# A change to a kernel

A Trainium2 kernel in raw Bass. Each change is traced through the code before it is run; then its result is given, and at the end why.

## The inputs

From the reference program:

~~~python
kernel_name = 'mk_conv_seq_d1_conv_nhwc192_e599f2'
_drawn_inputs = setup_inputs
def setup_inputs(seed: int = 0):
    np.random.seed(seed)
    _w = jnp.asarray
    def _rec_inputs():
        import jax
        import jax.numpy as jnp
        _gk = jax.random.key(seed)
        x = 7.572e-06 + 1 * jax.random.normal(jax.random.fold_in(_gk, 1), (16, 56, 56, 192), jnp.float32)
        return x
    x = _rec_inputs()
    def _L0_conv_setup():
        import jax, jax.numpy as jnp
        import numpy as np
        WS = 7
        SHIFT = 3
        NH = 6
        def layernorm(x, w, b, eps=1e-05):
            mu = jnp.mean(x, axis=-1, keepdims=True)
            var = jnp.var(x, axis=-1, keepdims=True)
            return (x - mu) * jax.lax.rsqrt(var + eps) * w + b
        key = jax.random.key(seed)
        ks = jax.random.split(key, 8)
        B, H, W, C = (16, 56, 56, 192)
        hid = 4 * C
        s = lambda k, shape, fan: jax.random.normal(k, shape, jnp.float32) * fan ** (-0.5)
        return {'x': jax.random.normal(ks[0], (B, H, W, C), jnp.float32), 'ln1_w': jnp.ones((C,), jnp.float32), 'ln1_b': jnp.zeros((C,), jnp.float32), 'qkv_w': s(ks[1], (C, 3 * C), C), 'qkv_b': jnp.zeros((3 * C,), jnp.float32), 'proj_w': s(ks[2], (C, C), C), 'proj_b': jnp.zeros((C,), jnp.float32), 'ln2_w': jnp.ones((C,), jnp.float32), 'ln2_b': jnp.zeros((C,), jnp.float32), 'mlp_w1': s(ks[3], (C, hid), C), 'mlp_b1': jnp.zeros((hid,), jnp.float32), 'mlp_w2': s(ks[4], (hid, C), hid), 'mlp_b2': jnp.zeros((C,), jnp.float32)}
    _L0_conv_all = _L0_conv_setup()
    _L0_conv_in = {k: v for k, v in _L0_conv_all.items() if k in ('ln1_w', 'ln1_b', 'qkv_w', 'qkv_b', 'proj_w', 'proj_b', 'ln2_w', 'ln2_b', 'mlp_w1', 'mlp_b1', 'mlp_w2', 'mlp_b2', )}
    del _L0_conv_all
    return {
        "x": x,
        "L0_conv_ln1_w": _L0_conv_in["ln1_w"],
        "L0_conv_ln1_b": _L0_conv_in["ln1_b"],
        "L0_conv_qkv_w": _L0_conv_in["qkv_w"],
        "L0_conv_qkv_b": _L0_conv_in["qkv_b"],
        "L0_conv_proj_w": _L0_conv_in["proj_w"],
        "L0_conv_proj_b": _L0_conv_in["proj_b"],
        "L0_conv_ln2_w": _L0_conv_in["ln2_w"],
        "L0_conv_ln2_b": _L0_conv_in["ln2_b"],
        "L0_conv_mlp_w1": _L0_conv_in["mlp_w1"],
        "L0_conv_mlp_b1": _L0_conv_in["mlp_b1"],
        "L0_conv_mlp_w2": _L0_conv_in["mlp_w2"],
        "L0_conv_mlp_b2": _L0_conv_in["mlp_b2"],
    }
def setup_inputs(seed=0):
    import zlib
    import numpy as np
    out = dict(_drawn_inputs(seed))
    spreads = {'L0_conv_ln1_w': (1.0, 0.2),
     'L0_conv_ln1_b': (0.0, 0.1),
     'L0_conv_qkv_b': (0.0, 0.1),
     'L0_conv_proj_b': (0.0, 0.1),
     'L0_conv_ln2_w': (1.0, 0.2),
     'L0_conv_ln2_b': (0.0, 0.1),
     'L0_conv_mlp_b1': (0.0, 0.1),
     'L0_conv_mlp_b2': (0.0, 0.1)}
    factors = {}
    for name, (base, spread) in spreads.items():
        noise = np.random.default_rng([zlib.crc32(name.encode()), seed]).standard_normal(out[name].shape)
        drawn = base * np.exp(spread * noise) if base else spread * noise
        out[name] = jnp.asarray(drawn.astype(out[name].dtype))
    for name, factor in factors.items():
        out[name] = (out[name] * factor).astype(out[name].dtype)
    return out
~~~

## The kernel

This version passes the check below. Parts that the changes do not touch are left out, as marked.

~~~python
from contextlib import ExitStack
import numpy as np
import concourse.bass as bass
from concourse import mybir
ALU = mybir.AluOpType
ACT = mybir.ActivationFunctionType
AX = mybir.AxisListType
F32 = mybir.dt.float32
F32R = mybir.dt.float32r
IMAGES, SIDE, C = 16, 56, 192
WS, SHIFT, HEADS = 7, 3, 6
HD = C // HEADS
TOK = WS * WS
ROWS_W = SIDE // WS
GROUPS = IMAGES * ROWS_W
WIN = ROWS_W
PAIRS = WIN // 2
WIDE = 64
PAIR = WIDE + TOK
COLS = WIN * WIDE
M = WIN * TOK
TAIL = WIDE - TOK
BLOCKS = 4
PART = M // BLOCKS
HID = 4 * C
KC = HID // 128
A, B = 128, C - 128
SCALE = float(HD) ** -0.5
EPS = 1e-5
MOVES = 5
PROB_BLOCKS = ((0, 0), (0, 1), (4, 1), (1, 0), (1, 1), (5, 1), (2, 0), (2, 1), (4, 0), (3, 0), (3, 1), (5, 0))
TILES = 2 * HEADS
def swin_kernel(nc, x, ln1_w, ln1_b, qkv_w, qkv_b, proj_w, proj_b, ln2_w, ln2_b, mlp_w1, mlp_b1, mlp_w2,
                mlp_b2, out):
    with ExitStack() as ctx:
        def sb(name, shape, dt=F32):
            return ctx.enter_context(nc.sbuf_tensor(name, shape, dt))
        def sem(name):
            return ctx.enter_context(nc.semaphore(name))
        ident = sb("ident", [128, 128])
        raw_qkv = sb("raw_qkv", [128, 2, 3 * C])
        raw_proj = sb("raw_proj", [128, 2, C])
        raw_w1 = sb("raw_w1", [128, 2, HID])
        w2 = sb("w2", [128, KC, C])
        w2h = sb("w2h", [128, KC, A], F32R)
        w2l = sb("w2l", [128, KC, A], F32R)
        w2s = sb("w2s", [128, KC, 2 * B], F32R)
        wqkv = sb("wqkv", [128, 4, 3 * C], F32R)
        wproj = sb("wproj", [128, 4, C], F32R)
        w1 = sb("w1", [128, 4, HID], F32R)
        lnw = sb("lnw", [128, 2, 2])
        lnb = sb("lnb", [128, 2, 2])
        bias = sb("bias", [128, 5 + KC])
        biasf = sb("biasf", [128, 5 + KC])
        projb = sb("projb", [PART, C])
        projbv = sb("projbv", [PART, C])
        b2 = sb("b2", [128, 2])
        mhalf = sb("mhalf", [PART, BLOCKS])
        eps = sb("eps", [PART, BLOCKS])
        xin = sb("xin", [PART, 2, BLOCKS, C])
        xb = sb("xb", [PART, 2, BLOCKS, C])
        st1 = sb("st1", [PART, BLOCKS, 6])
        mv1 = sb("mv1", [PART, BLOCKS, 2])
# ... lines 64 to 98 left out
        ps = ctx.enter_context(nc.psum_tensor("ps", [128, 8, 512], F32))
        QK = (7, 1, 6)
        V = 2
        S = (4, 5, 0, 1)
        T2 = 6
        H = (4, 5, 2, 3, 7, 6)
        Y = (4, 5)
        TY = (2, 3)
        T1 = 0
        TP = (4, 2)
        PV = 2
        PROJ = (2, 3)
        OFFSETS = (4, 7)
        PROJ_OFFSET = 3
        Q_CUT = M // 2 + TAIL
        ln1_loaded = sem("ln1_loaded")
        consts_loaded = sem("consts_loaded")
        weight_loaded = [sem(f"{w}_loaded") for w in ("qkv", "proj", "w1", "w2")]
        ident_ready = sem("ident_ready")
        w_hi = sem("w_hi")
        w_lo = sem("w_lo")
        bias_mm = sem("bias_mm")
        bias_ready = sem("bias_ready")
        projb_mm = sem("projb_mm")
        projb_ready = sem("projb_ready")
# ... lines 124 to 163 left out
        def wait(eng, s, per_group, group, k):
            v = group * per_group + k
            if not isinstance(v, int) or v > 0:
                eng.wait_ge(s, v)
        def span(p):
            return slice(PART * p, PART * (p + 1))
        def spaced(cols):
            return cols.rearrange("p (w t) -> p w t", t=WIDE)[:, :, 0:TOK]
        def packed(cols):
            return cols.rearrange("p (w t) -> p w t", t=TOK)
        def in_windows(cols):
            return cols.rearrange("p (w r c) -> p w r c", w=WIN, c=WS)
        def in_rows(cols):
            return cols.rearrange("p (r w c) -> p w r c", r=WS, w=WIN)
        def blocks_of(cols, odd):
            return cols.rearrange("p (h e t) -> p h e t", e=2, t=PART)[:, :, odd, :]
        def stacked(cols):
            return cols.rearrange("p (h t) -> p h t", t=PART)
        def by_window_parity(cols):
            return cols.rearrange("p (u w c) -> p w u c", w=2, c=WS)
        def outputs(part):
            return ps[:, PV:PV + 2, part * M // 2:(part + 1) * M // 2].rearrange("p w (u c) -> p w u c", c=WS)
        def half_of(t, half):
            return t[:, TILES * half:TILES * (half + 1)]
# ... lines 188 to 199 left out
        def iterations(eng, body, last=GROUPS - 4):
# ... lines 201 to 207 left out
        def attends(i):
            return not isinstance(i, int) or i < GROUPS
        def feeds(i):
            return not isinstance(i, int) or i > 0
        def more(i):
            return not isinstance(i, int) or i < GROUPS - 1
        def normalise(eng, i, half):
            wait(eng, p_rcp, 2, i, half + 1)
            eng.tensor_tensor(half_of(prob, half)[:, :, 0:TOK], half_of(prob, half)[:, :, 0:TOK],
                              half_of(rcp, half).unsqueeze(2).broadcast_to([128, TILES, TOK]), ALU.mult)\
               .then_inc(p_norm[half], 1)
        def qkv_pieces(raw, w):
            qk = raw[:, 0:2 * C].rearrange("p (a n) -> p a n", n=C)
            yield qk[:, :, 0:A], w[:, 0:2 * A].rearrange("p (a n) -> p a n", n=A)
            yield qk[:, :, A:C], w[:, 2 * A:2 * C].rearrange("p (a n) -> p a n", n=B)
            yield raw[:, 2 * C:3 * C], w[:, 2 * C:3 * C]
        QKV, PROJ_W, W1, W2 = range(4)
        LOADS = (4, 2, 4, 1)
        NLN1, NCONST = 7, 5 + KC
        Q0, K0, V0, QK1, V1, HID0 = range(6)
        block = ctx.enter_context(nc.Block())
        @block.sync
        def _(sp):
            def small(dst, v, lo, shape, loaded):
                sp.dma_start(dst, bass.AP(v.tensor, v.offset + lo, shape)).then_inc(loaded, 16)
            def load_norm(dst, v, loaded):
                small(dst[:, 0:1], v, 0, [[1, A], [1, 1]], loaded)
                small(dst[:, 1:2], v, A, [[0, 2], [1, B], [1, 1]], loaded)
            def load_x(g_row, win_row, parity):
                for p0, np_, blocks, off, ap in moves(g_row, win_row):
                    sp.dma_start(xin[p0:p0 + np_, parity, blocks, :], bass.AP(x.tensor, off, ap))\
                      .then_inc(x_loaded[parity], 16)
            def load_weight(n, raw, w):
                sp.dma_start(raw[:, 0, :], w[0:A, :]).then_inc(weight_loaded[n], 16)
                cols = w.shape[1]
                sp.dma_start(raw[:, 1, :], bass.AP(w.tensor, w.offset + A * cols, [[0, 2], [cols, B], [1, cols]]))\
                  .then_inc(weight_loaded[n], 16)
            load_x(0, 0, 0)
            load_weight(QKV, raw_qkv, qkv_w)
            load_norm(lnw[:, 0, :], ln1_w, weight_loaded[QKV])
            load_norm(lnb[:, 0, :], ln1_b, ln1_loaded)
            for col, lo in ((Q0, 0), (K0, C), (V0, 2 * C)):
                small(bias[:, col:col + 1], qkv_b, lo, [[1, A], [1, 1]], ln1_loaded)
            small(bias[:, QK1:QK1 + 1], qkv_b, A, [[C, 2], [1, B], [1, 1]], ln1_loaded)
            small(bias[0:B, V1:V1 + 1], qkv_b, 2 * C + A, [[1, B], [1, 1]], ln1_loaded)
            small(projb[:, :], proj_b, 0, [[0, PART], [1, C]], consts_loaded)
            load_x(0, 1, 1)
            load_weight(PROJ_W, raw_proj, proj_w)
            load_weight(W1, raw_w1, mlp_w1)
            load_norm(lnw[:, 1, :], ln2_w, weight_loaded[W1])
            load_norm(lnb[:, 1, :], ln2_b, consts_loaded)
            for k in range(KC):
                small(bias[:, HID0 + k:HID0 + k + 1], mlp_b1, 128 * k, [[1, 128], [1, 1]], consts_loaded)
            small(b2[:, 0:1], mlp_b2, 0, [[1, A], [1, 1]], consts_loaded)
            small(b2[:, 1:2], mlp_b2, A, [[0, 2], [1, B], [1, 1]], consts_loaded)
            sp.dma_start(w2[:, :, :], mlp_w2.rearrange("(k p) n -> p k n", p=128))\
              .then_inc(weight_loaded[W2], 16)
            def body(i, parity):
                if not isinstance(i, int) or i < GROUPS - 2:
                    nxt = i + 2
                    wait(sp, z1_done, 1, i, 1)
                    wait(sp, xb_done, 1, i, 1)
                    load_x(nxt // ROWS_W, nxt % ROWS_W, parity)
                if feeds(i):
                    prev = i - 1
                    wait(sp, yo_done, 2, prev, 2)
                    for p0, np_, blocks, off, ap in moves(prev // ROWS_W, prev % ROWS_W):
                        sp.dma_start(bass.AP(out.tensor, off, ap), yo[p0:p0 + np_, 1 - parity, blocks, :])\
                          .then_inc(stored[1 - parity], 16)
            iterations(sp, body)
            sp.wait_ge(stored[0], 16 * MOVES * (GROUPS // 2))
            sp.wait_ge(stored[1], 16 * MOVES * (GROUPS // 2))
        @block.gpsimd
        def _(pool):
            pool.memset(ident[:, :], 0.0).then_inc(ident_ready, 1)
            pool.wait_ge(ident_ready, 1)
            pool.affine_select(out=ident[:, :], in_=ident[:, :], compare_op=ALU.not_equal, fill=1.0, base=0,
# ... lines 285 to 299 left out
            def rstd(mv, ve, rs, mv_done, ve_done, rs_done, grp, used):
                wait(pool, mv_done, 1, grp, 1)
                wait(pool, used, 1, grp - 1, 1)
                pool.tensor_tensor(ve[:, :], mv[:, :, 1], eps[:, :], ALU.add).then_inc(ve_done, 1)
                wait(pool, ve_done, 1, grp, 1)
                pool.tensor_tensor(rs[:, :], ve[:, :], mhalf[:, :], ALU.pow).then_inc(rs_done, 1)
# ... lines 306 to 313 left out
            def gelu_parts(prev):
                wait(pool, y_done, 1, prev - 1, 1)
                for m in range(KC):
                    wait(pool, gh_done, KC, prev, m + 1)
                    pool.tensor_tensor(gl[:, m, :], g[:, m, :], gh[:, m, :].bitcast(F32), ALU.subtract)\
                        .then_inc(gl_done, 1)
# ... lines 320 to 324 left out
            def body(i, parity):
                if more(i):
                    wait(pool, z2_done, 1, i - 1, 1)
                    add_proj_bias(i + 1, 1 - parity)
                if attends(i):
                    normalise(pool, i, 0)
                if feeds(i):
                    gelu_parts(i - 1)
                if attends(i):
                    if more(i + 1):
                        rstd(mv1, ve1, rs1, mv1_done, ve1_done, rs1_done, i + 2, z1_done)
                if more(i):
                    pad_windows(i + 1)
                if attends(i):
                    rstd(mv2, ve2, rs2, mv2_done, ve2_done, rs2_done, i, z2_done)
            iterations(pool, body)
        @block.vector
        def _(dve):
# ... lines 343 to 351 left out
            def norm_apply(src, mv, rs, pieces, grp, mv_done, rs_done, z_done):
                wait(dve, rs_done, 1, grp, 1)
                wait(dve, mv_done, 1, grp, 1)
                for z, p, features in pieces:
                    last = dve.tensor_scalar(z, src[:, p, features], mv[:, p, 0:1], rs[:, p:p + 1],
                                             ALU.subtract, ALU.mult)
                last.then_inc(z_done, 1)
            def low_parts1(grp):
                wait(dve, zh1_done, 2, grp, 1)
                dve.tensor_tensor(in_windows(zl1c[:, :]), in_rows(ps[:, T1, 0:M]), in_windows(zh1c[:, 0, :]).bitcast(F32),
                                  ALU.subtract).then_inc(zl1_done, 1)
                wait(dve, zh1_done, 2, grp, 2)
                dve.tensor_tensor(in_windows(zh1c[0:64, 1, :]), in_rows(ps[64:128, T1 + 1, 0:M]),
                                  in_windows(zh1c[64:128, 1, :]).bitcast(F32), ALU.subtract).then_inc(zl1_done, 1)
# ... lines 366 to 369 left out
            def low_narrow2(grp):
                for odd in range(2):
                    hi, lo = slice(64 * odd, 64 * odd + 64), slice(64 - 64 * odd, 128 - 64 * odd)
                    wait(dve, zh2_done, 3, grp, 2 + odd)
                    last = dve.tensor_tensor(blocks_of(zh2[lo, 1, :], odd), stacked(ps[hi, T2 + 1, 0:M // 2]),
                                             blocks_of(zh2[hi, 1, :], odd).bitcast(F32), ALU.subtract)
                last.then_inc(zl2_done, 1)
            def queries_45(grp):
                wait(dve, qk_done, 3, grp, 1)
                for r, src in ((slice(64, 128), slice(0, M // 2)), (slice(0, 64), slice(M // 2, M))):
                    last = dve.tensor_scalar(qB[r, 0:M // 2], ps[0:64, QK[2], src], biasf[0:64, QK1:QK1 + 1], None, ALU.add)
                last.then_inc(qb_ready, 1)
            def stats1(grp, parity):
                wait(dve, x_loaded[parity], 16 * MOVES, grp // 2, 16 * MOVES)
                wait(dve, z1_done, 1, grp - 1, 1)
                norm_stats(xin[:, parity, :, :], st1, mv1, bn1, mv1_done, grp)
            def apply1(grp, parity):
                wait(dve, t1_done, 1, grp - 1, 1)
                pieces = [(z1[:, p, :], p, slice(0, C)) for p in range(BLOCKS)]
                norm_apply(xin[:, parity, :, :], mv1, rs1, pieces, grp, mv1_done, rs1_done, z1_done)
            def offset_bias(n, tiles):
                dve.wait_ge(bias_mm, n + 1)
                for p, cols in tiles:
                    last = dve.tensor_tensor(biasf[0:p, cols], ps[0:p, OFFSETS[n], cols], bias[0:p, cols], ALU.add)
                last.then_inc(bias_ready, 1)
            def low_weight(n, pieces):
                dve.wait_ge(w_hi, n + 1)
                for lo, raw, hi, weight in pieces:
                    if weight is None:
                        last = dve.tensor_tensor(lo, raw, hi.bitcast(F32), ALU.subtract)
                    else:
                        last = dve.scalar_tensor_tensor(lo, raw, weight, hi.bitcast(F32), ALU.mult, ALU.subtract)
                last.then_inc(w_lo, 1)
            stats1(0, 0)
            apply1(0, 0)
            low_weight(QKV, [(lo, raw, hi, lnw[:, 0, part:part + 1]) for part in range(2)
                             for (raw, lo), (_, hi) in zip(qkv_pieces(raw_qkv[:, part, :], wqkv[:, 2 * part + 1, :]),
                                                           qkv_pieces(raw_qkv[:, part, :], wqkv[:, 2 * part, :]))])
            low_parts1(0)
            dve.wait_ge(ln1_loaded, 16 * NLN1)
            offset_bias(0, ((128, slice(Q0, QK1 + 1)), (B, slice(V1, V1 + 1))))
            dve.wait_ge(bias_ready, 1)
            queries_45(0)
            stats1(1, 1)
            low_weight(PROJ_W, [(wproj[:, 2 * part + 1, :], raw_proj[:, part, :], wproj[:, 2 * part, :], None)
                                for part in range(2)])
            dve.wait_ge(consts_loaded, 16 * NCONST)
            dve.wait_ge(projb_mm, 1)
            dve.tensor_tensor(projbv[:, :], ps[0:PART, PROJ_OFFSET, 0:C], projb[:, :], ALU.add).then_inc(projb_ready, 1)
            def low_mlp_weights():
                low_weight(W1, [(w1[:, 2 * part + 1, :], raw_w1[:, part, :], w1[:, 2 * part, :], lnw[:, 1, part:part + 1])
                                for part in range(2)])
                low_weight(W2, [(w2l[:, :, :], w2[:, :, 0:A], w2h[:, :, :], None),
                                (w2s[:, :, B:2 * B], w2[:, :, A:C], w2s[:, :, 0:B], None)])
            def scores(i, part):
                slots = slice(TILES * part, TILES * (part + 1))
                src = ps[:, S[2 * part]:S[2 * part] + 2, 0:TILES // 2 * TOK]
                if part == 0:
                    wait(dve, pt_done, 2, i - 1, 2)
                    wait(dve, s_done, 1, i, 1)
                src = src.rearrange("p r (q k) -> p r q k", k=TOK)
                peak, p = mx[:, slots], prob[:, slots, 0:TOK]
                dve.tensor_reduce(peak, src, AX.X, ALU.max).then_inc(smax, 1)
                wait(dve, smax, 2, i, part + 1)
                dve.tensor_tensor(p.rearrange("p (r q) k -> p r q k", r=2), src,
                                  peak.rearrange("p (r q) -> p r q", r=2).unsqueeze(3)
                                      .broadcast_to([128, 2, TILES // 2, TOK]), ALU.subtract).then_inc(s_sub, 1)
            def residual(i, parity, half):
                wait(dve, proj_done, 2, i, half + 1)
                dve.tensor_tensor(x2[:, parity, 2 * half:2 * half + 2, :],
                                  ps[0:PART, PROJ[half], :].rearrange("p (q n) -> p q n", n=256)[:, :, 0:C],
                                  xb[:, parity, 2 * half:2 * half + 2, :], ALU.add).then_inc(x2_done, 1)
            def result(prev, parity):
                wait(dve, stored[parity], 16 * MOVES, prev // 2, 0)
                for part, features in enumerate((slice(0, A), slice(A, C))):
                    n = features.stop - features.start
                    wait(dve, ty_done, 2, prev, part + 1)
                    dve.tensor_tensor(yo[:, parity, :, features],
                                      ps[0:PART, TY[part], 0:BLOCKS * n].rearrange("p (q n) -> p q n", n=n),
                                      x2[:, parity, :, features], ALU.add).then_inc(yo_done, 1)
            def narrow_result(prev):
                wait(dve, yn_ready, 1, prev, 1)
                for odd in range(2):
                    last = dve.tensor_tensor(stacked(yTb[64 * odd:64 * odd + 64, :]), blocks_of(ps[0:B, Y[1], 0:M], odd),
                                             blocks_of(yn[:, :], odd), ALU.add)
                last.then_inc(yTb_ready, 1)
            def row_sums(i, half):
                wait(dve, p_exp, 2, i, half + 1)
                dve.tensor_reduce(half_of(psum_row, half), half_of(prob, half)[:, :, 0:TOK], AX.X, ALU.add)\
                   .then_inc(p_sum, 1)
                wait(dve, p_sum, 2, i, half + 1)
                dve.reciprocal(half_of(rcp, half), half_of(psum_row, half)).then_inc(p_rcp, 1)
            def body(i, parity):
                prev = i - 1
                if attends(i):
                    scores(i, 0)
                if feeds(i):
                    low_wide2(prev)
                if attends(i):
                    scores(i, 1)
                if feeds(i):
                    low_narrow2(prev)
                if not feeds(i):
                    dve.wait_ge(consts_loaded, 16 * NCONST)
                    offset_bias(1, ((128, slice(HID0, HID0 + KC)),))
                if attends(i):
                    row_sums(i, 0)
                    row_sums(i, 1)
                    normalise(dve, i, 1)
                if more(i):
                    apply1(i + 1, 1 - parity)
                if more(i + 1) and attends(i):
                    stats1(i + 2, parity)
                if attends(i):
                    wait(dve, oh_ready, 2, i, 2)
                    dve.tensor_tensor(by_window_parity(ol[:, :]), outputs(0), by_window_parity(oh[:, 0, :]).bitcast(F32),
                                      ALU.subtract).then_inc(ol_ready, 1)
                    dve.tensor_tensor(by_window_parity(oh[64:128, 1, :]), outputs(1)[0:64],
                                      by_window_parity(oh[0:64, 1, :]).bitcast(F32), ALU.subtract).then_inc(ol_ready, 1)
                if more(i):
                    low_parts1(i + 1)
                if not feeds(i):
                    low_mlp_weights()
                if attends(i):
                    wait(dve, xb_done, 1, i, 1)
                    wait(dve, yo_done, 2, i - 2, 2)
                    wait(dve, z2_done, 1, i - 1, 1)
                    for half in range(2):
                        residual(i, parity, half)
                    wait(dve, x2_done, 2, i, 2)
                    norm_stats(x2[:, parity, :, :], st2, mv2, bn2, mv2_done, i)
                    if more(i):
                        queries_45(i + 1)
                if feeds(i):
                    narrow_result(prev)
                if attends(i):
                    z2_pieces = []
                    for h in range(BLOCKS // 2):
                        z2_pieces += [(z2[:, h, 0:C], 2 * h, slice(0, C)), (z2[:, h, C:C + B], 2 * h + 1, slice(A, C)),
                                      (z2[:, h, C + B:2 * C], 2 * h + 1, slice(0, A))]
                    wait(dve, t2_done, 1, i - 1, 1)
                    norm_apply(x2[:, parity, :, :], mv2, rs2, z2_pieces, i, mv2_done, rs2_done, z2_done)
                if feeds(i):
                    result(prev, 1 - parity)
            iterations(dve, body)
        @block.scalar
        def _(act):
            def high_parts1(grp):
                wait(act, t1_done, 1, grp, 1)
                act.activation(in_windows(zh1c[:, 0, :]), in_rows(ps[:, T1, 0:M]), ACT.Copy).then_inc(zh1_done, 1)
                act.activation(in_windows(zh1c[64:128, 1, :]), in_rows(ps[64:128, T1 + 1, 0:M]), ACT.Copy)\
                   .then_inc(zh1_done, 1)
# ... lines 522 to 528 left out
            def keys_45(grp):
                wait(act, s_done, 1, grp - 1, 1)
                wait(act, qk_done, 3, grp, 1)
                for r, src in ((slice(64, 128), slice(0, M // 2)), (slice(0, 64), slice(M // 2, M))):
                    act.activation(kB[r, :], ps[64:128, QK[2], src], ACT.Identity, bias=biasf[64:128, QK1:QK1 + 1])
# ... lines 534 to 540 left out
            def values(i):
                wait(act, v_done, 1, i, 1)
                wait(act, pv_done, 1, i - 1, 1)
                act.activation(vt[:, :, :], ps[0:PAIR + 1, V:V + 2, :].rearrange("p b (q n) -> p (b q) n", n=256)[:, :, 0:C],
                               ACT.Copy).then_inc(v_ready, 1)
            def gelu(prev, m):
                wait(act, h_done, KC, prev, m + 1)
                act.activation(g[:, m, :], ps[:, H[m], 0:M], ACT.Gelu, bias=biasf[:, HID0 + m:HID0 + m + 1])\
                   .then_inc(g_done, 1)
            def high_gelu(prev, m):
                wait(act, g_done, KC, prev, m + 1)
                act.activation(gh[:, m, :], g[:, m, :], ACT.Copy).then_inc(gh_done, 1)
            def exponential(i, half):
                wait(act, s_sub, 2, i, half + 1)
                scores = half_of(prob, half)[:, :, 0:TOK]
                act.activation(scores, scores, ACT.Exp, scale=SCALE).then_inc(p_exp, 1)
            def narrow_result(prev):
                wait(act, y_done, 1, prev, 1)
                wait(act, yTb_ready, 1, prev - 1, 1)
                act.activation(yn[:, :], ps[B:2 * B, Y[1], 0:M], ACT.Identity, bias=b2[B:2 * B, 1:2]).then_inc(yn_ready, 1)
            def wide_result(prev):
                wait(act, ty_done, 2, prev - 1, 2)
                act.activation(yT[:, :], ps[:, Y[0], 0:M], ACT.Identity, bias=b2[:, 0:1]).then_inc(yT_ready, 1)
            def high_weight(n, pieces):
                act.wait_ge(weight_loaded[n], 16 * LOADS[n])
                for hi, raw, weight in pieces:
                    last = act.activation(hi, raw, ACT.Copy, scale=weight)
                last.then_inc(w_hi, 1)
            def high_mlp_weights():
                high_weight(W1, [(w1[:, 2 * part, :], raw_w1[:, part, :], lnw[:, 1, part:part + 1]) for part in range(2)])
                high_weight(W2, [(w2h[:, :, :], w2[:, :, 0:A], 1.0), (w2s[:, :, 0:B], w2[:, :, A:C], 1.0)])
            high_weight(QKV, [(hi, raw, lnw[:, 0, part:part + 1]) for part in range(2)
                              for raw, hi in qkv_pieces(raw_qkv[:, part, :], wqkv[:, 2 * part, :])])
            high_parts1(0)
            act.wait_ge(bias_ready, 1)
            keys_45(0)
            heads_0123(0)
            high_weight(PROJ_W, [(wproj[:, 2 * part, :], raw_proj[:, part, :], 1.0) for part in range(2)])
            act.wait_ge(pads_ready, 2)
            def body(i, parity):
                prev = i - 1
                if feeds(i):
                    wait(act, h_done, KC, prev - 1, KC)
                    high_parts2(prev)
                if attends(i):
                    exponential(i, 0)
                    values(i)
                    exponential(i, 1)
                if feeds(i):
                    wait(act, spare_done, 2, prev - 1, 2)
                    act.activation(spare[:, :], ident[0:1, 0:1], ACT.Gelu).then_inc(spare_done, 1)
                    for m in range(4):
                        gelu(prev, m)
                    high_gelu(prev, 0)
                    high_gelu(prev, 1)
                if attends(i):
                    wait(act, pv_done, 1, i - 1, 1)
                    for half in range(2):
                        wait(act, pt_done, 2, i, half + 1)
                        act.activation(half_of(pt, half).rearrange("p (r s) q -> p r s q", r=2),
                                       ps[:, TP[half]:TP[half] + 2, 0:384]
                                       .rearrange("p r (s t) -> p r s t", t=64)[:, :, :, 0:TOK],
                                       ACT.Copy).then_inc(pt_ready, 1)
                if feeds(i):
                    high_gelu(prev, 2)
                    gelu(prev, 4)
                    gelu(prev, 5)
                    for m in range(3, KC):
                        high_gelu(prev, m)
                if attends(i):
                    wait(act, proj_done, 2, i - 1, 2)
                    wait(act, pv_done, 1, i, 1)
                    act.activation(by_window_parity(oh[:, 0, :]), outputs(0), ACT.Copy).then_inc(oh_ready, 1)
                    act.activation(by_window_parity(oh[0:64, 1, :]), outputs(1)[0:64], ACT.Copy).then_inc(oh_ready, 1)
                if more(i):
                    wait(act, zpad_done, 1, i, 1)
                    high_parts1(i + 1)
                if feeds(i):
                    wait(act, spare_done, 2, prev, 1)
                    act.activation(spare[:, :], ident[0:1, 0:1], ACT.Exp).then_inc(spare_done, 1)
                    narrow_result(prev)
                    wide_result(prev)
                else:
                    high_mlp_weights()
                    act.wait_ge(bias_ready, 2)
                if more(i):
                    keys_45(i + 1)
                    heads_0123(i + 1)
            iterations(act, body)
        @block.tensor
        def _(pe):
            def transposes1():
                for p in range(BLOCKS):
                    for part in range(2):
                        last = pe.transpose(ps[:, T1 + part, span(p)], z1[:, p, 64 * part:64 * part + 128],
                                            ident[0:PART, 0:PART])
                last.then_inc(t1_done, 1)
            def transposes2():
                for p in range(BLOCKS):
                    a0 = (C + B) * (p % 2)
                    pe.transpose(ps[:, T2, span(p)], z2[:, p // 2, a0:a0 + A], ident[0:PART, 0:PART])
                for h in range(BLOCKS // 2):
                    last = pe.transpose(ps[:, T2 + 1, span(h)], z2[:, h, A:A + 2 * B], ident[0:PART, 0:PART])
                last.then_inc(t2_done, 1)
            def offsets(n, raw, tiles):
                for col, p0, c0, m in tiles:
                    dst = ps[p0:p0 + m, OFFSETS[n], col:col + 1]
                    pe.matmul(dst, raw[:, 0, c0:c0 + m], lnb[:, n, 0:1], start=True, stop=False)
                    last = pe.matmul(dst, raw[0:64, 1, c0:c0 + m], lnb[0:64, n, 1:2], start=False, stop=True)
                last.then_inc(bias_mm, 1)
            def proj_offset():
                dst = ps[0:PART, PROJ_OFFSET, 0:C]
                pe.matmul(dst, biasf[:, V0:V0 + 1].broadcast_to([A, PART]), raw_proj[:, 0, :], start=True, stop=False)
                pe.matmul(dst, biasf[0:B, V1:V1 + 1].broadcast_to([B, PART]), raw_proj[0:B, 1, :], start=False, stop=True)\
                  .then_inc(projb_mm, 1)
            def project(dst, zh, zl, w, cols, tokens=None, passes=range(5), waits={}):
                operands = ((zh[:, 0, :], 0), (zh[:, 0, :], 1), (zl[:, :], 0), (zh[:, 1, :], 2), (zh[:, 1, :], 3))
                for n in passes:
# ... lines 659 to 666 left out
                return last
            def qk(i, tiles):
                wait(pe, zh1_done, 2, i, 2)
                wait(pe, zl1_done, 2, i, 2)
                for t in tiles:
                    project(ps[:, QK[t], 0:M], zh1c, zl1c, wqkv, lambda w, part: w[:, part, 128 * t:128 * t + 128])\
                        .then_inc(qk_done, 1)
# ... lines 674 to 682 left out
            def s(i):
                def scores(bank, q, k, row, first, pair, at):
                    for e in range(2):
                        c0 = (first + 2 * e + pair) * TOK
                        last = pe.matmul(ps[64 * e:64 * e + 64, bank, at * TOK:at * TOK + TOK], q[row:row + 32, c0:c0 + WIDE],
                                         k[row:row + 32, c0:c0 + TOK], start=True, stop=True)
                    return last
# ... lines 690 to 719 left out
            def mlp2(prev, high, low):
                wide, narrow = ps[:, Y[0], 0:M], ps[:, Y[1], 0:M]
                for k in high:
                    if k == 0 and attends(prev + 1):
                        wait(pe, pt_ready, 2, prev + 1, 1)
                    wait(pe, gh_done, KC, prev, k + 1)
                    pe.matmul(wide, w2h[:, k, :], gh[:, k, :], start=(k == 0), stop=False)
                    pe.matmul(wide, w2l[:, k, :], gh[:, k, :], start=False, stop=False)
                    pe.matmul(narrow, w2s[:, k, :], gh[:, k, :], start=(k == 0), stop=False)
                for k in low:
                    wait(pe, gl_done, KC, prev, k + 1)
                    pe.matmul(wide, w2h[:, k, :], gl[:, k, :], start=False, stop=(k == KC - 1))
                    last = pe.matmul(narrow, w2s[:, k, :], gl[:, k, :], start=False, stop=(k == KC - 1))
# ... lines 733 to 745 left out
            def turn_probs(i):
                wait(pe, v_ready, 1, i, 1)
                for half in range(2):
                    wait(pe, p_norm[half], 1, i, 1)
                    if feeds(i):
                        wait(pe, g_done, KC, i - 1, 2 * half + 2)
                    for n in range(TILES // 2):
                        b = TILES // 2 * half + n
# ... lines 754 to 773 left out
            def proj(i):
                if isinstance(i, int) and i == 0:
                    pe.wait_ge(w_lo, PROJ_W + 1)
                wait(pe, ol_ready, 2, i, 2)
                for p in range(BLOCKS):
                    last = project(ps[0:PART, PROJ[p // 2], 256 * (p % 2):256 * (p % 2) + C], oh, ol, wproj,
                                   lambda w, part: w[:, part, :], tokens=span(p))
                    if p % 2:
                        last.then_inc(proj_done, 1)
            pe.wait_ge(ident_ready, 2)
            wait(pe, z1_done, 1, 0, 1)
            transposes1()
            pe.wait_ge(weight_loaded[QKV], 16 * LOADS[QKV])
            pe.wait_ge(ln1_loaded, 16 * NLN1)
            offsets(0, raw_qkv, ((Q0, 0, 0, A), (K0, 0, C, A), (V0, 0, 2 * C, A), (QK1, 0, A, B),
                                 (QK1, B, C + A, B), (V1, 0, 2 * C + A, B)))
            pe.wait_ge(pads_ready, 1)
            pe.wait_ge(w_lo, QKV + 1)
            qk(0, (2,))
            qk(0, (1, 0))
            pe.wait_ge(weight_loaded[PROJ_W], 16 * LOADS[PROJ_W])
            pe.wait_ge(bias_ready, 1)
            proj_offset()
            pe.wait_ge(pads_ready, 2)
            pe.wait_ge(projb_ready, 1)
            def body(i, parity):
                prev = i - 1
                if attends(i):
                    s(i)
                if feeds(i):
                    wait(pe, z2_done, 1, prev, 1)
                    wait(pe, x2_done, 2, prev, 2)
                    transposes2()
                if attends(i):
                    v(i)
                if feeds(i):
                    if isinstance(prev, int) and prev == 0:
                        pe.wait_ge(weight_loaded[W2], 16 * LOADS[W2])
                        pe.wait_ge(w_lo, W2 + 1)
                    mlp1(prev)
                else:
                    pe.wait_ge(weight_loaded[W1], 16 * LOADS[W1])
                    pe.wait_ge(consts_loaded, 16 * NCONST)
                    offsets(1, raw_w1, [(HID0 + k, 0, 128 * k, 128) for k in range(KC)])
                    pe.wait_ge(bias_ready, 2)
                if attends(i):
                    turn_probs(i)
                if more(i):
                    wait(pe, z1_done, 1, i + 1, 1)
                    wait(pe, s_sub, 2, i, 2)
                    transposes1()
                if feeds(i):
                    mlp2(prev, (0, 1), (0, 1))
                if attends(i):
                    pv(i)
                if feeds(i):
                    mlp2(prev, (2, 3), (2, 3))
                    mlp2(prev, (4,), ())
                if attends(i):
                    proj(i)
                if feeds(i):
                    mlp2(prev, (5,), (4, 5))
                if more(i):
                    qk(i + 1, (2,))
                    qk(i + 1, (1, 0))
                if feeds(i):
                    turn_result(prev)
            iterations(pe, body)
_INS = ["x"] + ["L0_conv_" + n for n in ("ln1_w", "ln1_b", "qkv_w", "qkv_b", "proj_w", "proj_b", "ln2_w", "ln2_b",
                                         "mlp_w1", "mlp_b1", "mlp_w2", "mlp_b2")]
def kernel(**inputs):
    import concourse.bacc as bacc
# ... lines 846 to 848 left out
    for name in _INS:
        a = np.ascontiguousarray(inputs[name])
        arrays[f"in_{name}"] = a
        args.append(nc.dram_tensor(f"in_{name}", a.shape, mybir.dt.from_np(a.dtype), kind="ExternalInput").ap())
    out = nc.dram_tensor("out", (IMAGES, SIDE, SIDE, C), F32, kind="ExternalOutput").ap()
# ... lines 854 to 857 left out
~~~

## The check

Each version is built for the chip and then run in the instruction-level simulator with its race detector on. The run must end, and the outputs must be finite and agree with the reference within bounds. A version can fail by a data race, a semaphore race, a deadlock, NaN or inf, wrong values, a read of memory that it has not written, or a refusal by the build. The simulator fills memory that was never written with NaN and refuses most reads of bytes that still belong to an earlier tile. The race detector takes semaphore waits and drains, with what follows from them, as order. Queue order serves between TensorE's matmuls and transposes, except in the row-tile case below; on another engine it does not order a compute instruction's write after an earlier compute instruction's read, whatever the distance. It also counts as data races, when nothing orders them, two engines on one PSUM bank and 32-partition quadrant, reads included; two matmuls from different row tiles of one tiling mode into one bank and quadrant; and two Pool instructions in which different Q7 cores both read or both write the same 16 partitions, the cores being counted from each operand's start partition. A wait on an engine's compute instruction covers its earlier compute instructions. Most reads of SBUF or PSUM bytes last written under another tensor's name are refused, padding included.

## Change 1, to the kernel above

~~~diff
--- before.py
+++ after.py
@@ -25,6 +25,7 @@
 HID = 4 * C
 KC = HID // 128
 A, B = 128, C - 128
+VECS1, VECS2 = 9, 6 + KC
 SCALE = float(HD) ** -0.5
 EPS = 1e-5
 MOVES = 5
@@ -48,13 +49,16 @@
         wqkv = sb("wqkv", [128, 4, 3 * C], F32R)
         wproj = sb("wproj", [128, 4, C], F32R)
         w1 = sb("w1", [128, 4, HID], F32R)
-        lnw = sb("lnw", [128, 2, 2])
-        lnb = sb("lnb", [128, 2, 2])
-        bias = sb("bias", [128, 5 + KC])
+        rows1 = sb("rows1", [VECS1, 128])
+        rows2 = sb("rows2", [VECS2, 128])
+        cols1 = sb("cols1", [128, VECS1])
+        cols2 = sb("cols2", [128, VECS2])
+        lnw = (cols1[:, 0:2], cols2[:, 0:2])
+        lnb = (cols1[:, 2:4], cols2[:, 2:4])
+        bias1, bias2, b2 = cols1[:, 4:9], cols2[:, 4:4 + KC], cols2[:, 4 + KC:6 + KC]
         biasf = sb("biasf", [128, 5 + KC])
         projb = sb("projb", [PART, C])
         projbv = sb("projbv", [PART, C])
-        b2 = sb("b2", [128, 2])
         mhalf = sb("mhalf", [PART, BLOCKS])
         eps = sb("eps", [PART, BLOCKS])
         xin = sb("xin", [PART, 2, BLOCKS, C])
@@ -111,8 +115,11 @@
         OFFSETS = (4, 7)
         PROJ_OFFSET = 3
         Q_CUT = M // 2 + TAIL
-        ln1_loaded = sem("ln1_loaded")
-        consts_loaded = sem("consts_loaded")
+        rows1_loaded = sem("rows1_loaded")
+        rows2_loaded = sem("rows2_loaded")
+        projb_loaded = sem("projb_loaded")
+        cols_mm = sem("cols_mm")
+        cols_ready = sem("cols_ready")
         weight_loaded = [sem(f"{w}_loaded") for w in ("qkv", "proj", "w1", "w2")]
         ident_ready = sem("ident_ready")
         w_hi = sem("w_hi")
@@ -222,46 +229,33 @@
             yield qk[:, :, A:C], w[:, 2 * A:2 * C].rearrange("p (a n) -> p a n", n=B)
             yield raw[:, 2 * C:3 * C], w[:, 2 * C:3 * C]
         QKV, PROJ_W, W1, W2 = range(4)
-        LOADS = (4, 2, 4, 1)
-        NLN1, NCONST = 7, 5 + KC
+        LOADS = (2, 2, 2, 1)
+        NROWS1, NROWS2 = 7, 7
+        VEC_BANK = 6
         Q0, K0, V0, QK1, V1, HID0 = range(6)
         block = ctx.enter_context(nc.Block())
         @block.sync
         def _(sp):
-            def small(dst, v, lo, shape, loaded):
+            def row(dst, v, lo, shape, loaded):
                 sp.dma_start(dst, bass.AP(v.tensor, v.offset + lo, shape)).then_inc(loaded, 16)
-            def load_norm(dst, v, loaded):
-                small(dst[:, 0:1], v, 0, [[1, A], [1, 1]], loaded)
-                small(dst[:, 1:2], v, A, [[0, 2], [1, B], [1, 1]], loaded)
+            def split_row(dst, at, v, loaded):
+                row(dst[at:at + 1, :], v, 0, [[A, 1], [1, A]], loaded)
+                row(dst[at + 1:at + 2, :].rearrange("o (r n) -> o r n", r=2), v, A, [[B, 1], [0, 2], [1, B]], loaded)
             def load_x(g_row, win_row, parity):
                 for p0, np_, blocks, off, ap in moves(g_row, win_row):
                     sp.dma_start(xin[p0:p0 + np_, parity, blocks, :], bass.AP(x.tensor, off, ap))\
                       .then_inc(x_loaded[parity], 16)
-            def load_weight(n, raw, w):
-                sp.dma_start(raw[:, 0, :], w[0:A, :]).then_inc(weight_loaded[n], 16)
-                cols = w.shape[1]
-                sp.dma_start(raw[:, 1, :], bass.AP(w.tensor, w.offset + A * cols, [[0, 2], [cols, B], [1, cols]]))\
-                  .then_inc(weight_loaded[n], 16)
             load_x(0, 0, 0)
-            load_weight(QKV, raw_qkv, qkv_w)
-            load_norm(lnw[:, 0, :], ln1_w, weight_loaded[QKV])
-            load_norm(lnb[:, 0, :], ln1_b, ln1_loaded)
-            for col, lo in ((Q0, 0), (K0, C), (V0, 2 * C)):
-                small(bias[:, col:col + 1], qkv_b, lo, [[1, A], [1, 1]], ln1_loaded)
-            small(bias[:, QK1:QK1 + 1], qkv_b, A, [[C, 2], [1, B], [1, 1]], ln1_loaded)
-            small(bias[0:B, V1:V1 + 1], qkv_b, 2 * C + A, [[1, B], [1, 1]], ln1_loaded)
-            small(projb[:, :], proj_b, 0, [[0, PART], [1, C]], consts_loaded)
+            split_row(rows1, 2, ln1_b, rows1_loaded)
+            row(rows1[4:7, :], qkv_b, 0, [[C, 3], [1, A]], rows1_loaded)
+            row(rows1[7:8, :].rearrange("o (r n) -> o r n", r=2), qkv_b, A, [[B, 1], [C, 2], [1, B]], rows1_loaded)
+            row(rows1[8:9, :].rearrange("o (r n) -> o r n", r=2), qkv_b, 2 * C + A, [[B, 1], [0, 2], [1, B]], rows1_loaded)
+            row(projb[:, :], proj_b, 0, [[0, PART], [1, C]], projb_loaded)
+            split_row(rows2, 0, ln2_w, rows2_loaded)
+            split_row(rows2, 2, ln2_b, rows2_loaded)
+            row(rows2[4:4 + KC, :], mlp_b1, 0, [[128, KC], [1, 128]], rows2_loaded)
+            split_row(rows2, 4 + KC, mlp_b2, rows2_loaded)
             load_x(0, 1, 1)
-            load_weight(PROJ_W, raw_proj, proj_w)
-            load_weight(W1, raw_w1, mlp_w1)
-            load_norm(lnw[:, 1, :], ln2_w, weight_loaded[W1])
-            load_norm(lnb[:, 1, :], ln2_b, consts_loaded)
-            for k in range(KC):
-                small(bias[:, HID0 + k:HID0 + k + 1], mlp_b1, 128 * k, [[1, 128], [1, 1]], consts_loaded)
-            small(b2[:, 0:1], mlp_b2, 0, [[1, A], [1, 1]], consts_loaded)
-            small(b2[:, 1:2], mlp_b2, A, [[0, 2], [1, B], [1, 1]], consts_loaded)
-            sp.dma_start(w2[:, :, :], mlp_w2.rearrange("(k p) n -> p k n", p=128))\
-              .then_inc(weight_loaded[W2], 16)
             def body(i, parity):
                 if not isinstance(i, int) or i < GROUPS - 2:
                     nxt = i + 2
@@ -387,10 +381,13 @@
                 wait(dve, t1_done, 1, grp - 1, 1)
                 pieces = [(z1[:, p, :], p, slice(0, C)) for p in range(BLOCKS)]
                 norm_apply(xin[:, parity, :, :], mv1, rs1, pieces, grp, mv1_done, rs1_done, z1_done)
-            def offset_bias(n, tiles):
+            def columns(n, dst, at):
+                dve.wait_ge(cols_mm, n + 1)
+                dve.tensor_copy(dst[:, :], ps[:, VEC_BANK, at:at + dst.shape[1]]).then_inc(cols_ready, 1)
+            def offset_bias(n, added, tiles):
                 dve.wait_ge(bias_mm, n + 1)
-                for p, cols in tiles:
-                    last = dve.tensor_tensor(biasf[0:p, cols], ps[0:p, OFFSETS[n], cols], bias[0:p, cols], ALU.add)
+                for p, lo, hi, at in tiles:
+                    last = dve.tensor_tensor(biasf[0:p, lo:hi], ps[0:p, OFFSETS[n], lo:hi], added[0:p, at:at + hi - lo], ALU.add)
                 last.then_inc(bias_ready, 1)
             def low_weight(n, pieces):
                 dve.wait_ge(w_hi, n + 1)
@@ -400,24 +397,25 @@
                     else:
                         last = dve.scalar_tensor_tensor(lo, raw, weight, hi.bitcast(F32), ALU.mult, ALU.subtract)
                 last.then_inc(w_lo, 1)
+            columns(0, cols1, 0)
             stats1(0, 0)
+            columns(1, cols2, VECS1)
             apply1(0, 0)
-            low_weight(QKV, [(lo, raw, hi, lnw[:, 0, part:part + 1]) for part in range(2)
+            low_weight(QKV, [(lo, raw, hi, lnw[0][:, part:part + 1]) for part in range(2)
                              for (raw, lo), (_, hi) in zip(qkv_pieces(raw_qkv[:, part, :], wqkv[:, 2 * part + 1, :]),
                                                            qkv_pieces(raw_qkv[:, part, :], wqkv[:, 2 * part, :]))])
             low_parts1(0)
-            dve.wait_ge(ln1_loaded, 16 * NLN1)
-            offset_bias(0, ((128, slice(Q0, QK1 + 1)), (B, slice(V1, V1 + 1))))
+            offset_bias(0, bias1, ((128, Q0, QK1 + 1, 0), (B, V1, V1 + 1, V1)))
             dve.wait_ge(bias_ready, 1)
             queries_45(0)
             stats1(1, 1)
             low_weight(PROJ_W, [(wproj[:, 2 * part + 1, :], raw_proj[:, part, :], wproj[:, 2 * part, :], None)
                                 for part in range(2)])
-            dve.wait_ge(consts_loaded, 16 * NCONST)
+            dve.wait_ge(projb_loaded, 16)
             dve.wait_ge(projb_mm, 1)
             dve.tensor_tensor(projbv[:, :], ps[0:PART, PROJ_OFFSET, 0:C], projb[:, :], ALU.add).then_inc(projb_ready, 1)
             def low_mlp_weights():
-                low_weight(W1, [(w1[:, 2 * part + 1, :], raw_w1[:, part, :], w1[:, 2 * part, :], lnw[:, 1, part:part + 1])
+                low_weight(W1, [(w1[:, 2 * part + 1, :], raw_w1[:, part, :], w1[:, 2 * part, :], lnw[1][:, part:part + 1])
                                 for part in range(2)])
                 low_weight(W2, [(w2l[:, :, :], w2[:, :, 0:A], w2h[:, :, :], None),
                                 (w2s[:, :, B:2 * B], w2[:, :, A:C], w2s[:, :, 0:B], None)])
@@ -469,9 +467,6 @@
                     scores(i, 1)
                 if feeds(i):
                     low_narrow2(prev)
-                if not feeds(i):
-                    dve.wait_ge(consts_loaded, 16 * NCONST)
-                    offset_bias(1, ((128, slice(HID0, HID0 + KC)),))
                 if attends(i):
                     row_sums(i, 0)
                     row_sums(i, 1)
@@ -480,6 +475,8 @@
                     apply1(i + 1, 1 - parity)
                 if more(i + 1) and attends(i):
                     stats1(i + 2, parity)
+                if not feeds(i):
+                    low_mlp_weights()
                 if attends(i):
                     wait(dve, oh_ready, 2, i, 2)
                     dve.tensor_tensor(by_window_parity(ol[:, :]), outputs(0), by_window_parity(oh[:, 0, :]).bitcast(F32),
@@ -489,7 +486,7 @@
                 if more(i):
                     low_parts1(i + 1)
                 if not feeds(i):
-                    low_mlp_weights()
+                    offset_bias(1, bias2, ((128, HID0, HID0 + KC, 0),))
                 if attends(i):
                     wait(dve, xb_done, 1, i, 1)
                     wait(dve, yo_done, 2, i - 2, 2)
@@ -567,14 +564,28 @@
                     last = act.activation(hi, raw, ACT.Copy, scale=weight)
                 last.then_inc(w_hi, 1)
             def high_mlp_weights():
-                high_weight(W1, [(w1[:, 2 * part, :], raw_w1[:, part, :], lnw[:, 1, part:part + 1]) for part in range(2)])
+                high_weight(W1, [(w1[:, 2 * part, :], raw_w1[:, part, :], lnw[1][:, part:part + 1]) for part in range(2)])
                 high_weight(W2, [(w2h[:, :, :], w2[:, :, 0:A], 1.0), (w2s[:, :, 0:B], w2[:, :, A:C], 1.0)])
-            high_weight(QKV, [(hi, raw, lnw[:, 0, part:part + 1]) for part in range(2)
+            def load_weight(n, raw, w):
+                act.dma_start(raw[:, 0, :], w[0:A, :]).then_inc(weight_loaded[n], 16)
+                cols = w.shape[1]
+                act.dma_start(raw[:, 1, :], bass.AP(w.tensor, w.offset + A * cols, [[0, 2], [cols, B], [1, cols]]))\
+                   .then_inc(weight_loaded[n], 16)
+            act.dma_start(rows1[0:1, :], bass.AP(ln1_w.tensor, ln1_w.offset, [[A, 1], [1, A]])).then_inc(rows1_loaded, 16)
+            act.dma_start(rows1[1:2, :].rearrange("o (r n) -> o r n", r=2),
+                          bass.AP(ln1_w.tensor, ln1_w.offset + A, [[B, 1], [0, 2], [1, B]])).then_inc(rows1_loaded, 16)
+            load_weight(QKV, raw_qkv, qkv_w)
+            load_weight(PROJ_W, raw_proj, proj_w)
+            load_weight(W1, raw_w1, mlp_w1)
+            act.dma_start(w2[:, :, :], mlp_w2.rearrange("(k p) n -> p k n", p=128)).then_inc(weight_loaded[W2], 16)
+            act.wait_ge(cols_ready, 1)
+            high_weight(QKV, [(hi, raw, lnw[0][:, part:part + 1]) for part in range(2)
                               for raw, hi in qkv_pieces(raw_qkv[:, part, :], wqkv[:, 2 * part, :])])
             high_parts1(0)
             act.wait_ge(bias_ready, 1)
             keys_45(0)
             heads_0123(0)
+            act.wait_ge(cols_ready, 2)
             high_weight(PROJ_W, [(wproj[:, 2 * part, :], raw_proj[:, part, :], 1.0) for part in range(2)])
             act.wait_ge(pads_ready, 2)
             def body(i, parity):
@@ -586,6 +597,8 @@
                     exponential(i, 0)
                     values(i)
                     exponential(i, 1)
+                if not feeds(i):
+                    high_mlp_weights()
                 if feeds(i):
                     wait(act, spare_done, 2, prev - 1, 2)
                     act.activation(spare[:, :], ident[0:1, 0:1], ACT.Gelu).then_inc(spare_done, 1)
@@ -621,7 +634,6 @@
                     narrow_result(prev)
                     wide_result(prev)
                 else:
-                    high_mlp_weights()
                     act.wait_ge(bias_ready, 2)
                 if more(i):
                     keys_45(i + 1)
@@ -645,8 +657,8 @@
             def offsets(n, raw, tiles):
                 for col, p0, c0, m in tiles:
                     dst = ps[p0:p0 + m, OFFSETS[n], col:col + 1]
-                    pe.matmul(dst, raw[:, 0, c0:c0 + m], lnb[:, n, 0:1], start=True, stop=False)
-                    last = pe.matmul(dst, raw[0:64, 1, c0:c0 + m], lnb[0:64, n, 1:2], start=False, stop=True)
+                    pe.matmul(dst, raw[:, 0, c0:c0 + m], lnb[n][:, 0:1], start=True, stop=False)
+                    last = pe.matmul(dst, raw[0:64, 1, c0:c0 + m], lnb[n][0:64, 1:2], start=False, stop=True)
                 last.then_inc(bias_mm, 1)
             def proj_offset():
                 dst = ps[0:PART, PROJ_OFFSET, 0:C]
@@ -780,15 +792,22 @@
                                    lambda w, part: w[:, part, :], tokens=span(p))
                     if p % 2:
                         last.then_inc(proj_done, 1)
+            def columns(n, rows, at, loaded, count):
+                pe.wait_ge(loaded, 16 * count)
+                k = rows.shape[0]
+                pe.transpose(ps[:, VEC_BANK, at:at + k], rows[:, :], ident[0:k, 0:k]).then_inc(cols_mm, 1)
             pe.wait_ge(ident_ready, 2)
+            columns(0, rows1, 0, rows1_loaded, NROWS1)
+            columns(1, rows2, VECS1, rows2_loaded, NROWS2)
+            pe.wait_ge(cols_ready, 1)
+            pe.wait_ge(weight_loaded[QKV], 16 * LOADS[QKV])
+            offsets(0, raw_qkv, ((Q0, 0, 0, A), (K0, 0, C, A), (V0, 0, 2 * C, A), (QK1, 0, A, B),
+                                 (QK1, B, C + A, B), (V1, 0, 2 * C + A, B)))
             wait(pe, z1_done, 1, 0, 1)
             transposes1()
-            pe.wait_ge(weight_loaded[QKV], 16 * LOADS[QKV])
-            pe.wait_ge(ln1_loaded, 16 * NLN1)
-            offsets(0, raw_qkv, ((Q0, 0, 0, A), (K0, 0, C, A), (V0, 0, 2 * C, A), (QK1, 0, A, B),
-                                 (QK1, B, C + A, B), (V1, 0, 2 * C + A, B)))
             pe.wait_ge(pads_ready, 1)
             pe.wait_ge(w_lo, QKV + 1)
+            pe.wait_ge(cols_ready, 2)
             qk(0, (2,))
             qk(0, (1, 0))
             pe.wait_ge(weight_loaded[PROJ_W], 16 * LOADS[PROJ_W])
@@ -813,9 +832,7 @@
                     mlp1(prev)
                 else:
                     pe.wait_ge(weight_loaded[W1], 16 * LOADS[W1])
-                    pe.wait_ge(consts_loaded, 16 * NCONST)
                     offsets(1, raw_w1, [(HID0 + k, 0, 128 * k, 128) for k in range(KC)])
-                    pe.wait_ge(bias_ready, 2)
                 if attends(i):
                     turn_probs(i)
                 if more(i):
@@ -833,6 +850,8 @@
                     proj(i)
                 if feeds(i):
                     mlp2(prev, (5,), (4, 5))
+                if not feeds(i):
+                    pe.wait_ge(bias_ready, 2)
                 if more(i):
                     qk(i + 1, (2,))
                     qk(i + 1, (1, 0))
~~~

### Trace

1. The hunks, in order.
- Constants: `VECS1, VECS2 = 9, 6 + KC`, that is 9 and 12.
- SBUF: `rows1` [9,128], `rows2` [12,128], `cols1` [128,9], `cols2` [128,12]. `lnw`, `lnb`, `bias1`, `bias2`, `b2` become views of the last two.
- Semaphores: `rows1_loaded`, `rows2_loaded`, `projb_loaded`, `cols_mm`, `cols_ready` replace `ln1_loaded` and `consts_loaded`.
- `LOADS = (2, 2, 2, 1)`, `NROWS1, NROWS2 = 7, 7`, `VEC_BANK = 6`.
- SP: vectors are loaded as rows; weight loads leave this queue.
- DVE: `columns(0)` and `columns(1)` copy bank 6 to `cols1` and `cols2`. `offset_bias(1)` moves later, `low_mlp_weights` earlier.
- ACT: issues the weight DMAs and the `ln1_w` rows, waits on `cols_ready`; `high_mlp_weights` moves earlier.
- PE: two transposes into bank 6, `offsets(0)` ahead of `transposes1`, and the `bias_ready` 2 wait moved down.

2. Row layout. `rows1` rows 0-1 are `ln1_w`, 2-3 `ln1_b`, 4-6 the first 128 of the q, k and v biases, 7 the q and k tails, 8 the v tail twice. The views `cols1[:, 0:2]`, `[:, 2:4]` and `[:, 4:9]` match, with QK1 at offset 3 and V1 at 4. `rows2` rows 0-1 are `ln2_w`, 2-3 `ln2_b`, 4-9 `mlp_b1`, 10-11 `mlp_b2`. With KC = 6, `bias2` is 4:10 and `b2` is 10:12. Each tail row has `[[B, 1], [0, 2], [1, B]]`, so partitions 64-127 of the transposed tail repeat 0-63, as the old loads did. The layout agrees, and every one of the 9 and 12 rows is written in full.

3. Counts. `rows1_loaded` gets 2 increments of 16 from ACT, 2 from `split_row(rows1, 2, ...)`, and 3 more: 112 = 16*7. `rows2_loaded` gets 2+2+1+2 = 7. Each weight gets two DMAs and W2 one, matching `LOADS`. The waits are for the full totals only, so the split over two issuing queues leaves no partial value that could pass. `projb_loaded` takes one DMA and a wait of 16.

4. Legality of the new operands. `pe.transpose(ps[:, VEC_BANK, at:at + k], rows[:, :], ident[0:k, 0:k])` contracts over k = 9 or 12 partitions into 128 PSUM partitions, fp32, in one bank: columns 0:9 and 9:21. Both start at partition 0, so their row tile is the same. `pe.wait_ge(ident_ready, 2)` precedes both. The `tensor_copy` has one PSUM input and writes fp32 to SBUF. ACT issues plain DMAs, which the Trainium skill's DMA page allows as hardware descriptor generation.

5. Bank 6 in time order. PE runs `columns(0, rows1, ...)`: wait `rows1_loaded` 112, transpose into bank 6 columns 0:9, `cols_mm` = 1. Next on PE comes `columns(1, rows2, VECS1, rows2_loaded, NROWS2)`: wait `rows2_loaded` 112, transpose into bank 6 columns 9:21, `cols_mm` = 2. Only after both comes `pe.wait_ge(cols_ready, 1)`. On DVE, `columns(0, cols1, 0)` does `dve.wait_ge(cols_mm, 1)` and then `dve.tensor_copy(dst[:, :], ps[:, VEC_BANK, 0:9])`.

6. Does anything order that DVE read against the second transpose? From DVE's side the copy needs only `cols_mm` at 1, which the first transpose gives. From PE's side the second transpose needs `rows2_loaded`, raised by SP DMAs. Those DMAs come after `load_x(0, 0, 0)` and the `rows1` loads in the SP stream, and no wait on a DVE signal stands ahead of them. `cols_ready` 1, the copy's own signal, is awaited on PE after the second transpose, and no other DVE signal is awaited on PE before it. So the path from copy to transpose is empty, and so is the reverse path, since the copy does not wait for `cols_mm` 2.

7. Do disjoint columns save it? The copy reads columns 0:9 and the transpose writes 9:21, but both cover all four quadrants of bank 6. The Trainium skill's PSUM page states that a TensorE write and a VectorE read in one bank and quadrant collide whether or not the bytes overlap, and that the guard must be by bank and quadrant. The check counts such a pair as a data race. This pair is unordered on every schedule, whether or not the timing makes them overlap.

8. The second copy and later bank 6 use. `columns(1, cols2, VECS1)` on DVE waits for `cols_mm` 2, after both transposes. The next printed PE write to bank 6 is `qk(0, (2,))`, behind `pe.wait_ge(cols_ready, 2)`. That side is closed.

9. Consumers of the columns. PE `offsets(0)` follows `cols_ready` 1; `offsets(1)` follows `cols_ready` 2. ACT waits on 1 before the QKV weights and on 2 before PROJ_W, so `b2` and `lnw[1]` are covered. DVE reads `lnw[0]` in `low_weight(QKV)` after `w_hi` 1, which ACT raised after `cols_ready` 1. `bias2` is read in body 0 after `w_hi` 3 and 4, which lie behind ACT's wait on 2. Each read has a completed writer.

10. Moved waits in trip 0. `offsets(1)` writes bank 7; the `bias_ready` 2 wait now stands before `qk(1, ...)`, whose tile 0 is bank 7. Printed uses between them go to banks 0-5, with `turn_probs` partly left out. ACT's `high_mlp_weights` follows both exponentials, whose `s_sub` comes from DVE `scores`, ahead of `low_mlp_weights` on DVE. DVE waits for `oh_ready` only later, and ACT gives that after the weights. PE's `offsets(1)` waits on loads alone, and `offset_bias(1)` needs only `bias_mm` 2 from it. No cycle appears. `offsets(0)` uses bank 4, `transposes1` banks 0 and 1, so their swap meets no shared bank.

11. Weighing. Counts, layout, consumers and moved waits hold as printed. The single fault is the unordered pair on bank 6: DVE's copy into `cols1` against PE's transpose of `rows2`. It arises in the prologue, before any value could reach the output, and does not depend on a rare schedule. The forecast is a data race through a PSUM bank conflict.

Verdict before the run: it fails with a data race (chance of passing: 5 in 100).

### Result

The version failed with a data race.

~~~text
PsumBankConflict: PSUM bank conflict (core 0): PE WRITE(ps) and the earlier DVE READ(ps) both use PSUM bank 6, partitions 0-31, and nothing orders them: the earlier instruction is DVE instruction #1 and engine PE is only synchronized with DVE instructions through #0.
Prior Instruction I-771 : DVE TensorCopy wait:S[cols_mm]>=1 out=[dt.float32@cols1_set:[[9, 128], [1, 9]]] in=[dt.float32@ps_set+3072:[[4096, 128], [1, 9]]]  update:S[cols_ready]++1
Current Instruction I-2245 :  PE Matmult wait:S[rows2_loaded]>=112 out=[dt.float32@ps_set+3081:[[4096, 128], [1, 12]]] in=[dt.float32@ident_set:[[128, 12], [1, 12]], dt.float32@rows2_set:[[128, 12], [1, 128]]] start_tensor_calc=True stop_tensor_calc=True is_transpose=True tile_size=(32, 128) tile_position=(0, 0)  update:S[cols_mm]++1
  Fi
~~~

## Trying a fix

Steps 6 and 7 found this fault: the message's PE transpose of `rows2` into bank 6 meets DVE instruction #1, the copy into `cols1`, while PE knows DVE only through #0. The repair must place the existing `cols_ready` 1 wait before that transpose.

~~~diff
--- before.py
+++ after.py
@@ -799,6 +799,6 @@
             pe.wait_ge(ident_ready, 2)
             columns(0, rows1, 0, rows1_loaded, NROWS1)
+            pe.wait_ge(cols_ready, 1)
             columns(1, rows2, VECS1, rows2_loaded, NROWS2)
-            pe.wait_ge(cols_ready, 1)
             pe.wait_ge(weight_loaded[QKV], 16 * LOADS[QKV])
             offsets(0, raw_qkv, ((Q0, 0, 0, A), (K0, 0, C, A), (V0, 0, 2 * C, A), (QK1, 0, A, B),
~~~

PE now issues the second transpose only after the copy of columns 0:9 has completed. That copy needs only `cols_mm` 1, from the first transpose, so no cycle arises, and no count changes. `offsets(0)` still follows the wait. The remaining risk is a fault in later code that this early failure hid, most likely around the moved `bias_ready` 2 wait and the left-out lines. A pass is likely. Chance of passing: 85 in 100.

The patched version passed the check.

The pass confirms the order that the patch adds (the patched version was not run on a chip), and the moved waits as part of the whole, not singly. It cures the fault, giving up the second transpose's overlap with the first copy. "The repair must place the existing `cols_ready` 1 wait before that transpose" is too strong: a separate bank for `rows2`, such as 7, would also keep the pair apart.

## Why change 1 failed

The deciding rule is the one of the Trainium skill's PSUM page: guard PSUM by bank and quadrant, because disjoint columns of one bank still collide. Before the change no such guard was needed here, since the DMAs wrote the vectors straight into SBUF columns.

By the same page a chip would raise `PSUM_COLLISION`, and the copy could read wrong data, if the two overlapped in time; not run.

The trace in hindsight. Steps 5 to 7 decided it, and they hold.

Step 2 is false in "Each tail row has `[[B, 1], [0, 2], [1, B]]`": row 7 uses `[[B, 1], [C, 2], [1, B]]`, holding the q tail then the k tail. Its "as the old loads did" is also false for V1, which the old code loaded only into `bias[0:B, V1:V1 + 1]`. Neither affects the finding.

Step 10 rests partly on the left-out lines of `turn_probs`, and also on `pv`, which runs between the same two points, is left out whole and is not named there. The patched version keeps the moved waits, the counts and the row layout, so under this check those doubts close.

To carry over. When two engines use one PSUM bank and quadrant, check that each access by one is ordered against each access by the other, one way or the other and reads included, even where the columns are disjoint.
